# A change to a kernel

A Trainium2 kernel in raw Bass for eight cores. Each change is traced through the code before it is run; then its result is given, and at the end why.

## The inputs

The reference program's inputs, by name, type and shape, before any split over the cores:

~~~text
x: float32 [8, 256, 256]
ctx_2048: float32 [8, 1601, 256]
mask_BxS2_ff1: float32 [8, 1601]
L0_xattn_ln_w: float32 [256]
L0_xattn_ln_b: float32 [256]
L0_xattn_wq: float32 [2048, 256]
L0_xattn_wq_scale: float32 []
L0_xattn_q_in_scale: float32 [256]
L0_xattn_wqx: float32 [2048, 256]
L0_xattn_wqx_scale: float32 []
L0_xattn_qx_in_scale: float32 [256]
L0_xattn_wk: float32 [1024, 256]
L0_xattn_wk_scale: float32 []
L0_xattn_k_in_scale: float32 [256]
L0_xattn_wv: float32 [1024, 256]
L0_xattn_wv_scale: float32 []
L0_xattn_v_in_scale: float32 [256]
L0_xattn_w_kv_x: float32 [2048, 256]
L0_xattn_qln_w: float32 [128]
L0_xattn_qln_b: float32 [128]
L0_xattn_kln_w: float32 [128]
L0_xattn_kln_b: float32 [128]
L0_xattn_qxln_w: float32 [128]
L0_xattn_qxln_b: float32 [128]
L0_xattn_kxln_w: float32 [128]
L0_xattn_kxln_b: float32 [128]
L0_xattn_wproj: float32 [256, 4096]
L0_xattn_proj_w_scale: float32 []
L0_xattn_proj_in_scale: float32 []
L0_xattn_proj_smooth: float32 [4096]
L0_ffn_factors: float32 [8, 256, 256]
L0_ffn_bias: float32 [256]
L1_xattn_Wq: float32 [256, 256]
L1_xattn_bq: float32 [256]
L1_xattn_Wk: float32 [256, 256]
L1_xattn_bk: float32 [256]
L1_xattn_Wv: float32 [256, 256]
L1_xattn_bv: float32 [256]
L1_xattn_Wqf: float32 [64, 16]
L1_xattn_Wkf: float32 [64, 16]
L1_xattn_Wo: float32 [256, 256]
L1_xattn_bo: float32 [256]
L1_ffn_W_syn: float32 [1024, 256]
L1_ffn_b_syn: float32 [1024]
L1_ffn_W_out: float32 [256, 1024]
L1_ffn_b_out: float32 [256]
L1_ffn_gamma: float32 [256]
L1_ffn_beta: float32 [256]
~~~

## The kernel

This version passes the check below. Parts that the changes do not touch are left out, as marked.

~~~python
from contextlib import ExitStack
import concourse.bass as bass
from concourse import mybir
F32 = mybir.dt.float32
BF16 = mybir.dt.bfloat16
F16 = mybir.dt.float16
U16 = mybir.dt.uint16
U32 = mybir.dt.uint32
I32 = mybir.dt.int32
ALU = mybir.AluOpType
ACT = mybir.ActivationFunctionType
AX = mybir.AxisListType
CORES, P = 8, 128
S, H, T = 256, 256, 1601
NG, HPG, D = 8, 2, 128
ST, KC = S // P, H // P
# ... lines 17 to 20 left out
UNITS = 1 + HPG * ST
STEPS = NG * UNITS
TP = TT * P
WCOLS = (2 * HPG + 4) * D
WMAIN, WPROJ = KC * WCOLS, 2 * HPG * H
# ... lines 26 to 32 left out
LH, LD, LF = 16, 16, 64
VW = LD + 1
N = 1024
TOPK = int(N * (1.0 - 0.9))
TOPK_ROUNDS = -(-TOPK // 8)
VALUE_BITS = 31
SCALAR_BITS = 23
WARM, BUSY, LAST_ROUNDS = 6, [3, 3, 1, 1, 3], range(5, VALUE_BITS - SCALAR_BITS)
# ... lines 41 to 56 left out
def flat(ap):
    return ap.rearrange("p a b -> p (a b)")
def tile_rows(t):
    return P if t < TT - 1 else TAIL
class Seen:
    def __init__(self):
        self.n = {}
    def next(self, sem, by=1):
        self.n[id(sem)] = self.n.get(id(sem), 0) + by
        return self.n[id(sem)]
    def uses(self, sem):
        return self.next(sem) - 1
def build(nc, x, ctx_t, mask, wg, wp, cols, rows, ident_in, gamma, beta, factors, w_small, wf, wsyn, wout, bv_rows, out):
    es = ExitStack()
    with es:
# ... lines 72 to 75 left out
        def sem(name):
            return es.enter_context(nc.semaphore(name))
        ident, ones = sb("ident", [P, P]), sb("ones", [P, P])
# ... lines 79 to 87 left out
        b_syn_rows = sb("b_syn_rows", [P, N])
# ... lines 89 to 101 left out
        bd_sb = sb("bd_sb", [P, 2, 8 * LF])
# ... lines 103 to 115 left out
        proj_scale = sb("proj_scale", [P, NG])
        xres = sb("xres", [P, 3, ST, H])
        xn = sb("xn", [P, ST, H])
        xT_space = sb("xT_space", [P, KC * S])
        xT = xT_space[:].rearrange("p (k s) -> p k s", k=KC)
        bnst, mv = sb("bnst", [P, ST, 6]), sb("mv", [P, ST, 2])
        vare, rstd = sb("vare", [P, ST]), sb("rstd", [P, ST])
# ... lines 123 to 127 left out
        w16p = [sb(f"w16p{j}", [P, 2, WPROJ], F16) for j in range(2)]
# ... lines 129 to 146 left out
        fbf, fm = sb("fbf", [P, 2, S], BF16), sb("fm", [P, 2, S], BF16)
        fsum = xT_space[:, 0:S]
        kvT = xT_space[:, S:2 * S]
        catT = sb("catT", [P, 2, 2 * HPG, S], F16)
# ... lines 151 to 157 left out
        EARLY_LV = 2 * KC * H
# ... lines 159 to 162 left out
        syn_sb = w16m[0][:].rearrange("p a n -> p (a n)").bitcast(F32).rearrange("p (k n) -> p k n", k=KC)
        wout_sb = w16m[1][:].rearrange("p a n -> p (a n)").bitcast(F32).rearrange("p (c h) -> p c h", h=H)
        small_sb = wraw[0][:, 0:2 * KC * H].rearrange("p (m k h) -> p m k h", m=2, k=KC)
        fac_sb = wraw[1][:, 0:KC * H].rearrange("p (k h) -> p k h", k=KC)
        wdump = b_syn_rows[:].bitcast(BF16)
        gammav = wraw[0][:, 2 * KC * H:2 * KC * H + H]
        betav = wraw[0][:, 2 * KC * H + H:2 * KC * H + 2 * H]
        ffn_bias_rows, bo_rows = [wraw[0][:, 2 * KC * H + n * H:2 * KC * H + (n + 1) * H] for n in (2, 3)]
        b_out_rows = bvv
        facs = nat[:, 0:8 * KC * H].rearrange("p (r n) -> p r n", r=8)
        tern = [[kx16[:, 0].rearrange("p a n -> p (a n)").bitcast(F32)[:, 0:N],
                 v32[:, 0].rearrange("p t d -> p (t d)")[:, 0:N]], [nat[:, n * N:n * N + N] for n in range(2)]]
        magnitudes = kx16[:, 0].rearrange("p a n -> p (a n)")[:, 0:2 * N].bitcast(BF16)
# ... lines 176 to 181 stand in the diff
        den = sb("den", [P, ST * LH])
        m8 = sb("m8", [P, 8])
        bound = sb("bound", [P, 1])
        bound_bits = bound[:].bitcast(U16)
        lead, lead_next = sb("lead", [P, 1]), sb("lead_next", [P, 1])
        keys = zw[:, 0, :].bitcast(I32)
        count, step = sb("count", [P, 2]), sb("step", [P, 2])
        compared = [early[:, 24 * S:24 * S + N // 2].bitcast(BF16), pT_self[:].rearrange("p h t s -> p (h t s)")[:, 0:N // 2].bitcast(BF16)]
        yout = xn
        pS = ps("pS", [P, 4, 512])
        pT = [ps(f"pT{i}", [P, 512]) for i in range(2)]
        pO = ps("pO", [P, 512])
        pM = ps("pM", [P, 512])
        pS_all = pS[:, :, :].rearrange("p a b -> p (a b)")
        early_in, small_in, late_in = sem("early_in"), sem("small_in"), sem("late_in")
        ctx_in = [sem(f"ctx_in{k}") for k in range(KC)]
        bd_in, mask_in, syn_in, fac_in, out_sent = sem("bd_in"), sem("mask_in"), sem("syn_in"), sem("fac_in"), sem("out_sent")
        raw_in = [sem(f"raw{j}_in") for j in range(2)]
        NEARLY, NLATE = 3, 7
        pool_ok = sem("pool_ok")
        s_full, sc_full, s_free = sem("s_full"), sem("sc_full"), sem("s_free")
        t_full, t_free = [sem(f"t{i}_full") for i in range(2)], [sem(f"t{i}_free") for i in range(2)]
        kv_full, lv_full, o_full, r_full, o_free = sem("kv_full"), sem("lv_full"), sem("o_full"), sem("r_full"), sem("o_free")
        f_full, f_free = sem("f_full"), sem("f_free")
        m_full, p_full, m_free, x_free = sem("m_full"), sem("p_full"), sem("m_free"), sem("x_free")
        xvar_ready, xrstd_ready, xn_ready = sem("xvar_ready"), sem("xrstd_ready"), sem("xn_ready")
        xT_ready, xs_ready, xq_ready = sem("xT_ready"), sem("xs_ready"), sem("xq_ready")
        lsquares_ready, lsquares_full, ltop_ready, lroot_ready = [sem(n) for n in ("lsquares_ready", "lsquares_full", "ltop_ready", "lroot_ready")]
        ctx_top_ready, ctx_top_full, tops_ready, tops_full = [sem(n) for n in ("ctx_top_ready", "ctx_top_full", "tops_ready", "tops_full")]
        ctx_scaled, ctx_hi, ctx_ready = sem("ctx_scaled"), sem("ctx_hi"), sem("ctx_ready")
        small_ready, lscale_ready, ln16_ready = sem("small_ready"), sem("lscale_ready"), sem("ln16_ready")
        lk_ready, lkf_ready, lkf_used, lv_ready = sem("lk_ready"), sem("lkf_ready"), sem("lkf_used"), sem("lv_ready")
        w_scaled, w_hi, w_made, w_used = sem("w_scaled"), sem("w_hi"), sem("w_made"), sem("w_used")
        squares_ready, squares_full, wtop_ready = sem("squares_ready"), sem("squares_full"), sem("wtop_ready")
        nat_in, var_ready, norm_ready = sem("nat_in"), sem("var_ready"), sem("norm_ready")
        staged, lo_made = sem("staged"), sem("lo_made")
        max_ready, exp_done, p_ready = sem("max_ready"), sem("exp_done"), sem("p_ready")
        fq_in, fq_ready, cat_ready = sem("fq_in"), sem("fq_ready"), sem("cat_ready")
        diag_ready = sem("diag_ready")
        abs_ready, abs_scaled, fac_ready = sem("abs_ready"), sem("abs_scaled"), sem("fac_ready")
# ... lines 222 to 227 stand in the diff
        def operand(j, n):
            if n < 13:
                lo, w = [(0, 512), (512, 512), (1024, 256)][n - 10]
                return [qk16[:, j, a, lo:lo + w] for a in range(2)], w
            lo, w = 512 * (n - 13), 512 if n < 16 else P
            return [kx16[:, j, a, lo:lo + w] for a in range(2)], w
        def chunks(u):
            return [(0, 4), (4, 8)] if u == 0 else [(lo, min(lo + 4, TT)) for lo in range(0, TT, 4)]
        def turned(u, c):
            if u == 0:
                return pT[c % 2][:], flat(pT_self[:, c])
# ... lines 239 to 284 left out
        def _(sp_):
            def load_package(p):
                if p >= 2:
                    sp_.wait_ge(w_made, p - 1)
# ... lines 289 to 292 left out
            for dst, src in [(xres[:, 0, :, :], x.rearrange("(s p) h -> p s h", p=P)), (colv[:], cols), (ident[:], ident_in)]:
                sp_.dma_start(dst, src).then_inc(early_in, 16)
# ... lines 295 to 297 left out
            for dst, src in [(bvv[:], bv_rows), (mask_sb[:], mask)]:
                sp_.dma_start(dst, src).then_inc(mask_in, 16)
            for p in range(1, PACKAGES):
                load_package(p)
            sp_.wait_ge(w_used, NG)
            sp_.dma_start(syn_sb, wsyn).then_inc(syn_in, 16)
            sp_.dma_start(wout_sb, wout).then_inc(syn_in, 16)
            for n, m in enumerate((0, 3)):
                sp_.dma_start(small_sb[:, n, :, :], w_small[:, m, :, :]).then_inc(late_in, 16)
            sp_.dma_start(gammav, gamma).then_inc(late_in, 16)
            sp_.dma_start(betav, beta).then_inc(late_in, 16)
            sp_.dma_start(wraw[0][:, 2 * KC * H + 2 * H:2 * KC * H + 4 * H], rows[:, 0:2 * H]).then_inc(late_in, 16)
            sp_.dma_start(b_out_rows[:], rows[:, 2 * H:3 * H]).then_inc(late_in, 16)
            sp_.dma_start(b_syn_rows[:], rows[:, 3 * H:3 * H + N]).then_inc(late_in, 16)
            sp_.wait_ge(lo_made, 7 * NG)
# ... lines 313 to 318 left out
        def _(pool):
            seen = Seen()
            def x_rsqrt(s0=0, s1=ST):
                pool.wait_ge(xvar_ready, seen.next(xvar_ready))
                pool.tensor_tensor(vare[:, s0:s1], mv[:, s0:s1, 1], eps_col[:, s0:s1], ALU.add)
                pool.drain()
                pool.tensor_tensor(rstd[:, s0:s1], vare[:, s0:s1], half_col[:, s0:s1], ALU.pow).then_inc(xrstd_ready, 1)
            def normalise(batch):
                rows_, stats, n = [(nat[:, 0:ST * 5 * D].rearrange("p (r d) -> p r d", d=D), mv_q, ST * 5),
                                   (kn[:, 0:BATCH_A], mv_k[:, 0:BATCH_A], BATCH_A),
                                   (kn[:, BATCH_A:TT], mv_k[:, BATCH_A:TT], TT - BATCH_A)][batch]
                pool.wait_ge(var_ready, seen.next(var_ready))
# ... lines 331 to 335 left out
                pool.tensor_tensor(rows_, rows_, rstd_n[:, 0:n].unsqueeze(2).to_broadcast([P, n, D]), ALU.mult).then_inc(norm_ready, 1)
            def low_part(j, n):
                pool.wait_ge(staged, seen.next(staged))
                k = seen.n[id(staged)] - 1
                o, w = operand(j, n)
                pool.tensor_tensor(o[1], stage[:, k % 2, 0:w], o[0], ALU.subtract).then_inc(lo_made, 1)
            def round_outputs():
                k = seen.next(fq_ready) - 1
                g, h = divmod(k, 4)
                pool.wait_ge(fq_ready, k + 1)
                pool.tensor_tensor(fsum, fbf[:, k % 2, :], fm[:, k % 2, :], ALU.add)
                pool.drain()
                pool.tensor_tensor(catT[:, g % 2, h, :], fsum, fm[:, k % 2, :], ALU.subtract).then_inc(cat_ready, 1)
                pool.drain()
            def bound_by_bits():
                pool.memset(lead[:], 0.5 - 2.0 ** -(SCALAR_BITS + 1))
                pool.drain().then_inc(bound_ready, 1)
                for n in range(SCALAR_BITS):
# ... lines 354 to 356 left out
                    pool.tensor_scalar(lead[:], count[:, 0:1], N - 2 * TOPK + 1.0, lead_next[:], ALU.is_le, ALU.add).then_inc(bound_ready, 1)
# ... lines 358 to 377 left out
            normalise(1)
            low_part(0, 11)
            normalise(2)
            low_part(0, 13)
            for U in range(STEPS + 2):
# ... lines 383 to 389 stand in the diff
                    normalise(0)
                for slot in range(4):
                    for n, g in items_at(U, slot):
                        if n >= 10:
                            low_part(g % 2, n)
                if r == 4:
                    for _ in outputs_done:
                        round_outputs()
                if r == 2 and more:
                    normalise(1)
                if r == 3 and more:
                    normalise(2)
            for _ in range(2):
                for s in range(ST):
                    x_rsqrt(s, s + 1)
# ... lines 405 to 415 stand in the diff
        def _(act):
            seen = Seen()
            def copy(o, i, scale=1.0):
                return act.activation(o, i, ACT.Copy, scale=scale)
            def item(n, G, slot=0):
                j = G % 2
                bank, free = item_bank(slot, n)
                act.wait_ge(m_full, seen.next(m_full))
                if n < 2:
                    copy(flat(qn[:, n, 0:2, :]), bank[:, 0:256], gsp[:, j, 0:1])
                    i = copy(flat(qn[:, n, 2:4, :]), bank[:, 256:512], gsp[:, j, 1:2])
                    i.then_inc(free, 1)
                elif n == 2:
                    kv_ = bank.rearrange("p (s c) -> p s c", s=ST)
                    copy(qn[:, :, 4, :], kv_[:, :, 0:D], gsp[:, j, 2:3])
                    copy(v32[:, G % VALUES, TT:TT + ST, :], kv_[:, :, D:2 * D]).then_inc(free, 1)
                elif n < 10:
# ... lines 433 to 436 left out
                    copy(v32[0:m, G % VALUES, t:t + k, :], kv_[:, :, D:2 * D]).then_inc(free, 1)
                else:
# ... lines 439 to 443 left out
                    act.activation(stage[:, k % 2, 0:w], bank[:, 0:w], ACT.Identity, bias=ln16[:, 4 + c:5 + c],
                                   scale=ln16[:, c:c + 1]).then_inc(free, 1)
# ... lines 446 to 450 left out
            def weight_squares(p, cols):
# ... lines 452 to 455 left out
                for c in cols:
                    if c < 2 and p < NG:
                        part = [main[:, :, 0:6 * D], main[:, :, 6 * D:8 * D]][c]
# ... lines 459 to 466 left out
            def exps(U):
# ... lines 468 to 476 left out
                i.then_inc(s_free, 1)
                act.drain().then_inc(exp_done, 1)
            def take_turned(U, which):
                u = U % UNITS
                for c in range(len(chunks(u))):
                    if c // 2 == which:
                        full = seen.next(t_full[c % 2])
                        if not turned_by_vector(c):
                            src, dst = turned(u, c)
                            act.wait_ge(t_full[c % 2], full)
                            copy(dst, src).then_inc(t_free[c % 2], 1)
            def outputs(U, late):
                for g, h in finished_at(U, late):
                    k = seen.next(o_full) - 1
                    act.wait_ge(o_full, k + 1)
                    if k >= 2:
                        act.wait_ge(fq_ready, k - 1)
                    if h < 2:
                        copy(fq[:, k % 2, :], pO[:, 0:S], cat_scale[:, g, h:h + 1]).then_inc(o_free, 1)
# ... lines 496 to 498 left out
            def ternary(w, which, stages):
                inverse = absum[:, 2 + which:3 + which]
                work = [(ACT.Identity, dict(scale=inverse, bias=round_cols[:, 0:1])), (ACT.Identity, dict(bias=round_cols[:, 1:2])),
                        (ACT.Sign, {})]
                for n in stages:
                    func, kw = work[n]
                    for half in range(2):
                        dst = tern[which][half]
                        act.activation(dst, dst if n else w[:, half * N:half * N + N], func, **kw)
                    act.drain()
                if stages[-1] == len(work) - 1:
                    act.sem_inc(tern_made, 1)
            def x_transposed():
                for s in range(ST):
                    act.wait_ge(t_full[s], seen.next(t_full[s]))
                    copy(xT[:, :, s * P:s * P + P], pT[s][:, 0:KC * P].rearrange("p (k s) -> p k s", k=KC)).then_inc(t_free[s], 1)
# ... lines 515 to 517 left out
            for h in range(8):
                act.dma_start(bd_sb[LD * h:LD * h + LD, :, LF * h:LF * h + LF], wf).then_inc(bd_in, 16)
# ... lines 520 to 525 left out
            act.wait_ge(t_full[0], seen.next(t_full[0]))
# ... lines 527 to 536 left out
            for c in range(4):
                act.wait_ge(s_full, seen.next(s_full))
# ... lines 539 to 542 left out
                i.then_inc(s_free, 1)
# ... lines 544 to 548 left out
            for t in range(TT + 2):
                if t < TT:
# ... lines 551 to 554 left out
                    act.activation(lkfb[t % 2][0:m, :].rearrange("p (o r n) -> p r o n", o=KC, r=4),
                                   pS[0:m, :, 0:S].rearrange("p r (o n) -> p r o n", o=KC), ACT.Relu).then_inc(f_free, 1)
# ... lines 557 to 572 left out
            for U in range(STEPS + 1):
                G, r = divmod(U, UNITS)
                turns = 0 < U <= STEPS
# ... lines 576 to 580 left out
                if U < STEPS and r not in EXPS_LATE:
                    exps(U)
                for n, g in items_at(U, 1):
                    item(n, g, 1)
                if U < STEPS and r in EXPS_LATE:
                    exps(U)
# ... lines 587 to 593 stand in the diff
                if 0 < U < STEPS:
                    take_turned(U - 1, 1)
                for n, g in items_at(U, 3):
                    item(n, g, 3)
                if r in (1, 2) and G + 3 < PACKAGES:
                    weight_squares(G + 3, [[0], [1, 2]][r - 1])
                if G == NG - 1 and r == 1:
                    act.wait_ge(syn_in, 16 * 2)
                    for n, w in enumerate((syn_sb, wout_sb)):
# ... lines 603 to 609 stand in the diff
            ternary(flat(wout_sb), 1, [2])
            x_transposed()
            for o in range(KC):
# ... lines 613 to 622 stand in the diff
            for n in range(SCALAR_BITS):
                act.wait_ge(bound_ready, n + 1)
                act.activation(compared[0], keys, ACT.Sign, bias=lead[:], scale=-(2.0 ** -(SCALAR_BITS - n)), accum_out=count[:, 0:1])
                act.drain().then_inc(counted, 1)
            for f in range(4):
                act.wait_ge(t_full[f % 2], seen.next(t_full[f % 2]))
                s = 1 - f // 2
                act.activation(hidT[:, 4 * (f % 2):4 * (f % 2) + 4, s * P:s * P + P],
                               pT[f % 2][:].rearrange("p (c s) -> p c s", c=4), ACT.Relu).then_inc(t_free[f % 2], 1)
                act.drain().then_inc(hidT_ready, 1)
        @block.tensor
        def _(pe):
            seen = Seen()
            turned_at = {}
            def reuse(free):
                before = seen.uses(free)
                if before:
                    pe.wait_ge(free, before)
            def product(o, pairs, first=True, last=True, lax=False):
                for n, (a, b) in enumerate(pairs):
                    i = pe.matmul(o, a, b, start=first and n == 0, stop=last and n == len(pairs) - 1, skip_group_check=lax)
                return i
# ... lines 645 to 652 left out
            def item(n, G, slot=0, in_use=False):
# ... lines 654 to 656 left out
                if n == 0:
                    pe.wait_ge(w_made, G + 1)
                if n in (10, 13, 15):
                    pe.wait_ge(norm_ready, 3 * G + {10: 1, 13: 2, 15: 3}[n])
                bank, free = item_bank(slot, n)
                if in_use:
                    pe.wait_ge(s_free, seen.n[id(s_free)])
# ... lines 664 to 734 left out
            def outputs(U, late):
                for g, h, part, after in outputs_at(U):
# ... lines 737 to 748 left out
                    else:
                        tiles = {HALF[0]: range(0, TT // 2), HALF[1]: range(TT // 2, TT)}.get(part, range(TT))
                        i = product(pO[:, s0 * P:s1 * P], [(v32[0:tile_rows(t), g % VALUES, t, :],
                                                            pT_cross[0:tile_rows(t), h - 2, t, s0 * P:s1 * P])
                                                           for t in tiles], first=part != HALF[1], last=part != HALF[0])
                        if part not in (HALF[0], TILE[0]):
                            pe.wait_ge(diag_ready, 2 * HPG * g + 2 * (h - 2) + ST)
                            for s in range(ST):
                                i = pe.matmul(pO[:, S + s * P:S + s * P + P], ones[:], diag[:, 2 * (h - 2) + s, :], start=True, stop=True,
                                              skip_group_check=True)
                    if part not in (HALF[0], TILE[0]):
                        i.then_inc(o_full, 1)
            def project(g):
                pe.wait_ge(cat_ready, 4 * (g + 1))
                pe.wait_ge(w_made, g + 3)
                reuse(m_free)
                wp_ = w16p[g % 2][:].rearrange("p a (c h) -> p a c h", h=H)
                for s in range(ST):
# ... lines 767 to 772 stand in the diff
                for _ in range(n):
                    pe.matmul(pS[:, 3, :] if bank is None else bank, ident[:], bd_sb[:, 1, :], start=True, stop=True)
            def turn_tiles(ready):
                for s in range(ST):
                    pe.wait_ge(ready, seen.next(ready))
                    reuse(t_free[s])
# ... lines 779 to 790 stand in the diff
            pe.matmul(pM[:, 0:2], ones[:], lsquares[:], start=True, stop=True).then_inc(lsquares_full, 1)
            pe.wait_ge(xn_ready, seen.next(xn_ready))
            turn_x(xn)
            pe.wait_ge(ctx_top_ready, 1)
            pe.matmul(pO[:, 0:1], ones[:], wmax[:, 0, 0:1], start=True, stop=True).then_inc(ctx_top_full, 1)
            pe.wait_ge(bd_in, 16 * 8)
            stay_busy(WARM)
            pe.wait_ge(small_ready, 1)
            for c in range(4):
                if seen.next(s_free) > 2:
                    pe.wait_ge(s_free, c - 1)
                n = min(512, T - 512 * c)
                pe.wait_ge(ctx_ready, min(c, 2) + 1)
                for o in range(KC):
                    i = product(pS[:, 2 * (c % 2) + o, 0:n], [ab for k in range(KC) for ab in three(
                        [small16[:, a, 0, k, o * P:o * P + P] for a in range(2)], [ctx16[:, a, k, 512 * c:512 * c + n] for a in range(2)])])
                i.then_inc(s_full, 1)
            pe.wait_ge(tops_ready, 1)
            pe.matmul(pM[:, 0:16], ones[:], wmax[:, 2:4, :].rearrange("p k c -> p (k c)"), start=True, stop=True).then_inc(tops_full, 1)
# ... lines 810 to 860 left out
            for U in range(STEPS + 1):
# ... lines 862 to 872 left out
                if U == STEPS:
                    turn(U - 1, 1)
                outputs(U, 1)
                if U in (0, 2):
                    stay_busy(2, pT[1][:], t_free[1])
                for n, g in items_at(U, 2):
                    item(n, g, 2, in_use=r != 0 and U < STEPS)
                if 0 < U < STEPS:
                    turn(U - 1, 1)
                if r == 4 and 1 <= G < NG - 1:
                    project(G - 1)
                for n, g in items_at(U, 3):
                    item(n, g, 3)
                if U == 0:
                    turn_key_values()
                if G == NG - 1 and r == 2:
                    pe.wait_ge(abs_ready, 1)
# ... lines 890 to 899 stand in the diff
            stay_busy(BUSY[1])
            turn_tiles(xn_ready)
            reuse(s_free)
            seen.next(s_free)
            for s in range(ST):
                pe.wait_ge(xT_ready, seen.next(xT_ready))
                for o in range(KC):
                    i = product(pS[:, 2 + o, s * P:s * P + P], [(small_sb[:, 0, k, o * P:o * P + P], xT[:, k, s * P:s * P + P]) for k in range(KC)])
# ... lines 908 to 920 stand in the diff
            reuse(s_free)
            for s in range(ST):
# ... lines 923 to 930 stand in the diff
            turn_tiles(xn_ready)
            pe.wait_ge(syn_ready, 1)
            reuse(s_free)
# ... lines 934 to 941 stand in the diff
                    stay_busy(2 if n == 0 and k < TOPK_ROUNDS - 1 else 1)
                for f in range(2):
                    pe.wait_ge(hid_ready, 2 * n + f + 1)
                    reuse(t_free[f])
                    for c in range(4):
                        i = pe.transpose(pT[f][:, c * P:c * P + P], zw[:, s, (4 * f + c) * P:(4 * f + c + 1) * P], ident[:])
                    i.then_inc(t_full[f], 1)
                pe.wait_ge(wout_ready, 1)
                bank, free = [(pO, o_free), (pM, m_free)][n]
                reuse(free)
                y = bank[:, 0:H]
                for c in range(N // P):
                    if c % 4 == 0:
                        pe.wait_ge(hidT_ready, 2 * n + c // 4 + 1)
                    i = pe.matmul(y, hidT[:, c, s * P:s * P + P], wout_sb[:, c, :], start=(c == 0), stop=(c == N // P - 1))
                i.then_inc(y_full, 1)
        @block.vector
        def _(dve):
            seen = Seen()
            def ts(o, i, s1, op0, s2=None, op1=None):
                if op1 is None:
                    return dve.tensor_scalar(o, i, s1, None, op0)
                return dve.tensor_scalar(o, i, s1, s2, op0, op1)
            def statistics_x(src):
# ... lines 966 to 970 left out
                dve.drain().then_inc(xvar_ready, 1)
# ... lines 972 to 974 left out
            def apply_x(src, dst):
                dve.wait_ge(xrstd_ready, seen.next(xrstd_ready))
# ... lines 977 to 1019 left out
            def split_weights(p, piece=None, hi_by_scalar=False, last=True):
# ... lines 1021 to 1031 left out
                if last:
                    dve.drain().then_inc(w_made, 1)
            def statistics(batch):
                rows_, st, m_ = [([qn[:, s, h, :] for s in range(ST) for h in range(5)], bnst_q, mv_q),
                                 ([kn[:, t, :] for t in range(BATCH_A)], bnst_k[:, 0:BATCH_A], mv_k[:, 0:BATCH_A]),
                                 ([kn[:, t, :] for t in range(BATCH_A, TT)], bnst_k[:, BATCH_A:TT], mv_k[:, BATCH_A:TT])][batch]
                dve.wait_ge(nat_in, seen.next(nat_in))
# ... lines 1039 to 1054 left out
            def probabilities(U):
# ... lines 1056 to 1060 left out
                if u == 0:
                    for v in range(n):
                        part = xp[:, b, v * S:v * S + S]
                        i = ts(part, part, rinv[:, b, v:v + 1], ALU.mult)
                    i.then_inc(p_ready, 1)
                else:
                    if U > UNITS:
                        dve.wait_ge(o_full, 4 * (U // UNITS - 1) + (u - 1) // 2 + 3)
                    ts(diag[:, u - 1, :], ident[:], rinv[:, b, 0:1], ALU.mult).then_inc(diag_ready, 1)
            def take_turned(U, which):
                u = U % UNITS
                for c in range(len(chunks(u))):
                    if c // 2 == which:
                        full = seen.next(t_full[c % 2])
                        if turned_by_vector(c):
                            src, dst = turned(u, c)
                            dve.wait_ge(t_full[c % 2], full)
                            dve.tensor_copy(dst, src).then_inc(t_free[c % 2], 1)
            def exponents(dst, src):
                ts(dst.bitcast(U16), src.bitcast(U16), 0x7F80, ALU.bitwise_and)
                dve.drain()
                return ts(dst, dst, 2.0 ** -6, ALU.max, 1.5 * 2.0 ** 20, ALU.mult)
            def quantise(U, late):
                for g, h in finished_at(U, late):
                    k = seen.next(fq_in) - 1
                    dve.wait_ge(fq_in, k + 1)
                    if h >= 2:
                        dve.tensor_tensor(fq[:, k % 2, :], pO[:, S:2 * S], fraw[:, k % 2, :], ALU.mult).then_inc(o_free, 1)
                        dve.drain()
                    if k >= 2:
# ... lines 1091 to 1097 stand in the diff
                    i = dve.scalar_tensor_tensor(out=xres[:, 0, s, :], in0=pM[:, s * H:s * H + H], scalar=proj_scale[:, g:g + 1],
                                                 in1=xres[:, 0, s, :], op0=ALU.mult, op1=ALU.add)
                i.then_inc(m_free, 1)
            dve.wait_ge(early_in, 16 * NEARLY)
            dve.wait_ge(pool_ok, 1)
            layernorm(xres[:, 0, :, :], xn)
            statistics_x(xn)
# ... lines 1105 to 1108 left out
            ts(ltop[:], pM[:, 0:2], TINY, ALU.max).then_inc(ltop_ready, 1)
            apply_x(xn, xn)
            dve.sem_inc(xn_ready, 1)
# ... lines 1112 to 1128 left out
            def small_parts(c):
# ... lines 1130 to 1132 left out
                dve.scalar_tensor_tensor(out=lo, in0=stage[:, c, :], scalar=linv[:, 2 + c:3 + c], in1=hi,
                                         op0=ALU.mult, op1=ALU.subtract).then_inc(small_ready, 1)
# ... lines 1135 to 1152 left out
            def fp8_tokens(c):
# ... lines 1154 to 1160 left out
                dve.tensor_tensor(flat(xq[:, c, :, :]), fsum0, fm0[:, c, :], ALU.subtract).then_inc(xq_ready, 1)
# ... lines 1162 to 1192 left out
            def linear_values(t):
                m = tile_rows(t)
                dve.wait_ge(lv_full, t + 1)
                dve.scalar_tensor_tensor(out=lv[0:m, t, :, 0:LD], in0=pO[0:m, 0:H].rearrange("p (h c) -> p h c", h=LH),
                                         scalar=lscale[0:m, 1:2], in1=bvv[0:m, :].rearrange("p (h c) -> p h c", h=LH),
                                         op0=ALU.mult, op1=ALU.add).then_inc(o_free, 1)
# ... lines 1199 to 1230 left out
            def key_value_blocks():
                dve.wait_ge(kvT_full, 1)
                for n in range(2):
                    turned_ = pO[n * LF:n * LF + LF, 0:2 * P].rearrange("p (q c) -> p q c", c=32)[:, :, 0:VW]
                    i = dve.tensor_copy(kvbd[n * LF:n * LF + LF, :, n * VW:n * VW + VW], turned_)
                i.then_inc(o_free, 1)
                dve.drain().then_inc(kvbd_ready, 1)
            def sum_factors():
                dve.wait_ge(fac_in, 16)
                facf = flat(fac_sb)
                dve.tensor_tensor(facf, facs[:, 0, :], facs[:, 1, :], ALU.add)
                for n in range(2, 8):
                    dve.drain()
                    dve.tensor_tensor(facf, facf, facs[:, n, :], ALU.add)
                dve.drain()
                ts(facf, facf, 8.0 ** -0.5, ALU.mult)
                dve.drain().then_inc(fac_ready, 1)
            def ternary_less(w, which):
                dve.wait_ge(tern_made, which + 1)
                for half in range(2):
                    part = w[:, half * N:half * N + N]
# ... lines 1252 to 1262 stand in the diff
                turns = 0 < U <= STEPS
                if U < STEPS:
                    maxima(U)
                if r == 0 and G < NG:
                    weight_root(G + 2, pS[:, 2, 0:3])
                if U == 0:
# ... lines 1269 to 1271 left out
                if U == STEPS:
                    sum_factors()
                quantise(U, 0)
                if r == 0 and G < NG:
                    package_scales(G + 2)
                if r in PIECES and G < NG:
                    split_weights(G + 2, PIECES[r], last=r == 4)
# ... lines 1279 to 1291 left out
                if G == NG - 1 and r == 2:
                    dve.wait_ge(p_full, seen.next(p_full))
                    ts(absum[:, 0:2], pM[:, 0:2], 1.0 / (N * H), ALU.mult).then_inc(m_free, 1)
                    dve.drain()
                    ts(absum[:, 2:4], absum[:, 0:2], 1e-8, ALU.add)
# ... lines 1297 to 1299 left out
            def normed(src, s):
                dve.bn_stats(bnst[:, s, :], src[:, s, :])
                dve.drain()
                dve.bn_aggr(mv[:, s, :], bnst[:, s, :])
                dve.drain().then_inc(xvar_ready, 1)
            def apply_norm(src):
                for s in range(ST):
                    dve.wait_ge(xrstd_ready, seen.next(xrstd_ready))
                    ts(xn[:, s, :], src[:, s, :], mv[:, s, 0:1], ALU.subtract, rstd[:, s:s + 1], ALU.mult)
                    dve.drain().then_inc(xn_ready, 1)
            def add_rows(dst, src, rows_):
# ... lines 1311 to 1338 stand in the diff
                num = pS[:, s, 0:LH * VW].rearrange("p (h c) -> p h c", h=LH)
                ts(den_[:, s, :], num[:, :, LD], 1e-8, ALU.add)
                dve.drain()
                dve.reciprocal(den_[:, s, :], den_[:, s, :])
                dve.drain()
                i = dve.tensor_tensor(xn[:, s, :].rearrange("p (h c) -> p h c", h=LH), num[:, :, 0:LD],
                                      den_[:, s, :].unsqueeze(2).to_broadcast([P, LH, LD]), ALU.mult)
# ... lines 1346 to 1367 stand in the diff
                dve.max(m8[:], left)
                dve.drain().then_inc(round_done, 1)
                if r < TOPK_ROUNDS - 1:
# ... lines 1371 to 1376 stand in the diff
            dve.drain()
            for bit in reversed(range(VALUE_BITS - SCALAR_BITS)):
                dve.tensor_scalar(compared[1], z[:, 0, :], bound[:], None, ALU.is_ge, ALU.add, accum_out=count[:, 1:2])
                dve.drain()
                ts(step[:, 1:2], count[:, 1:2], TOPK - 0.5, ALU.is_lt, -float(1 << bit), ALU.mult)
                dve.drain().then_inc(round_done, 1)
                dve.scalar_tensor_tensor(out=bound_bits[:, 0:1], in0=bound_bits[:, 0:1], scalar=float((1 << bit) >> 1), in1=step[:, 1:2],
                                         op0=ALU.add, op1=ALU.add)
                dve.drain()
            hidden(0, bound[:])
            for n, s in enumerate((1, 0)):
                y = xres[:, 0, s, :]
                dve.wait_ge(y_full, n + 1)
                dve.tensor_tensor(y, (pO if n == 0 else pM)[:, 0:H], xres[:, 1, s, :], ALU.add)
                dve.drain()
                dve.bn_stats(bnst[:, s, :], y)
                dve.drain()
                dve.bn_aggr(mv[:, s, :], bnst[:, s, :])
                dve.drain().then_inc(xvar_ready, 1)
                ts(y, y, mv[:, s, 0:1], ALU.subtract)
                dve.drain()
                dve.wait_ge(xrstd_ready, seen.next(xrstd_ready))
                dve.scalar_tensor_tensor(out=y, in0=y, scalar=rstd[:, s:s + 1], in1=gammav, op0=ALU.mult, op1=ALU.mult)
                dve.drain()
                dve.tensor_tensor(yout[:, s, :], y, xres[:, 2, s, :], ALU.add).then_inc(out_ready, 1)
# ... lines 1402 to 1446 left out
~~~

## The check

Each version is built for the chip and then run in the instruction-level simulator with its race detector on. The run must end, and the outputs must be finite and agree with the reference within bounds. A version can fail by a data race, a semaphore race, a deadlock, NaN or inf, wrong values, a read of memory that it has not written, or a refusal by the build. The simulator fills memory that was never written with NaN and refuses most reads of bytes that still belong to an earlier tile.

## Change 1, to the kernel above

~~~diff
--- before.py
+++ after.py
@@ -176,6 +176,7 @@
         lqT = stage[:, :, 0:S]
         big = early
         lqf = big[:, 0:8 * S].rearrange("p (a s) -> p a s", a=8)
+        lqf4 = big[:, 0:8 * S].rearrange("p (o r s) -> p o r s", o=KC, r=4)
         hidT = big[:, 8 * S:16 * S].rearrange("p (a s) -> p a s", a=8)
         z = big[:, 16 * S:16 * S + ST * N].rearrange("p (s n) -> p s n", s=ST)
         zw = xp[:, :, 0:N]
@@ -222,6 +223,7 @@
         tern_made, syn_ready, wout_ready = sem("tern_made"), sem("syn_ready"), sem("wout_ready")
         lq_ready, lqf_ready, kvbd_ready, att_ready = sem("lq_ready"), sem("lqf_ready"), sem("kvbd_ready"), sem("att_ready")
         kvT_ready, kvT_full = sem("kvT_ready"), sem("kvT_full")
+        xres_ready, cat_last, lqf_full = sem("xres_ready"), sem("cat_last"), sem("lqf_full")
         z_full, hid_ready, hidT_ready, out_ready = sem("z_full"), sem("hid_ready"), sem("hidT_ready"), sem("out_ready")
         keys_ready, counted, bound_ready, round_done = sem("keys_ready"), sem("counted"), sem("bound_ready"), sem("round_done")
         y_full = sem("y_full")
@@ -383,7 +385,7 @@
                 G, r = divmod(U, UNITS)
                 more = G + 1 < NG
                 outputs_done = finished_at(U - 1, 0) + finished_at(U - 1, 1) if U else []
-                if r != 4:
+                if r != 4 and U <= STEPS:
                     for _ in outputs_done:
                         round_outputs()
                 if r == 1 and more:
@@ -405,11 +407,6 @@
             for s in range(ST):
                 x_rsqrt(s, s + 1)
             bound_by_bits()
-            pool.wait_ge(xn_ready, 1 + 3 * ST)
-            pool.wait_ge(late_in, 16 * NLATE)
-            for s in range(ST):
-                pool.tensor_tensor(xres[:, 2, s, :], xres[:, 2, s, :], betav, ALU.add)
-            pool.drain()
             x_rsqrt(1, 2)
             x_rsqrt(0, 1)
         @block.scalar
@@ -587,7 +584,7 @@
                 if U == STEPS:
                     take_turned(U - 1, 1)
                     act.wait_ge(abs_scaled, 1)
-                    ternary(flat(syn_sb), 0, range(2))
+                    ternary(flat(syn_sb), 0, [0])
                 outputs(U, 1)
                 for n, g in items_at(U, 2):
                     item(n, g, 2)
@@ -603,7 +600,7 @@
                         act.activation(magnitudes, flat(w), ACT.Abs, accum_out=absum[:, 4 + n:5 + n])
                         act.drain()
                     act.sem_inc(abs_ready, 1)
-            ternary(flat(syn_sb), 0, [2])
+            ternary(flat(syn_sb), 0, [1, 2])
             act.wait_ge(fac_ready, 1)
             ternary(flat(wout_sb), 1, range(2))
             x_transposed()
@@ -613,10 +610,9 @@
                 act.wait_ge(s_full, seen.next(s_full))
                 act.activation(lqT[:, o, :], pS[:, 2 + o, 0:S], ACT.Identity, bias=col["bq"][:, o:o + 1]).then_inc(s_free, 1)
                 act.drain().then_inc(lq_ready, 1)
-            for o in range(KC):
-                act.wait_ge(s_full, seen.next(s_full))
-                act.activation(flat(lqf[:, 4 * o:4 * o + 4, :]), flat(pS[:, 2 * o:2 * o + 2, :]), ACT.Relu).then_inc(s_free, 1)
-                act.drain().then_inc(lqf_ready, 1)
+            act.wait_ge(lqf_full, 1)
+            act.activation(lqf4[:, :, 0:2], pS[:, 0:2, :].rearrange("p r (o s) -> p o r s", o=KC), ACT.Relu).then_inc(s_free, 1)
+            act.drain().then_inc(lqf_ready, 1)
             x_transposed()
             x_transposed()
             act.wait_ge(keys_ready, 1)
@@ -767,6 +763,20 @@
                     i = product(pM[:, s * H:s * H + H], [(catT[:, g % 2, c, s * P:s * P + P], wp_[:, a, c, :])
                                                          for c in range(2 * HPG) for a in range(2)])
                 i.then_inc(p_full, 1)
+            def project_last(g):
+                wp_ = w16p[g % 2][:].rearrange("p a (c h) -> p a c h", h=H)
+                last = 2 * HPG - 1
+                def heads(s, part):
+                    return product(pS[:, s, 0:H], [(catT[:, g % 2, c, s * P:s * P + P], wp_[:, a, c, :]) for c in part for a in range(2)],
+                                   first=part[0] == 0, last=part[-1] == last, lax=True)
+                reuse(s_free)
+                pe.wait_ge(cat_ready, 4 * g + last)
+                pe.wait_ge(w_made, g + 3)
+                for s in range(ST):
+                    heads(s, range(last))
+                pe.wait_ge(cat_last, 1)
+                for s in range(ST):
+                    heads(s, [last]).then_inc(p_full, 1)
             def stay_busy(n, bank=None, free=s_free):
                 if id(free) in seen.n:
                     pe.wait_ge(free, seen.n[id(free)])
@@ -779,12 +789,17 @@
                     for k in range(KC):
                         i = pe.transpose(pT[s][:, k * P:k * P + P], xn[:, s, k * P:k * P + P], ident[:])
                     i.then_inc(t_full[s], 1)
+            def carry(src, more=()):
+                for s in range(ST):
+                    pe.wait_ge(xres_ready, seen.next(xres_ready))
+                    bank, free = [(pO, o_free), (pM, m_free)][s]
+                    reuse(free)
+                    product(bank[:, 0:H], [(ident[:], a) for a in (xres[:, src, s, :], *more)], last=False, lax=True)
             def by_tokens(weights):
                 for s in range(ST):
                     pe.wait_ge(xT_ready, seen.next(xT_ready))
-                    bank, free = [(pO, o_free), (pM, m_free)][s]
-                    reuse(free)
-                    product(bank[:, 0:H], [(xT[:, k, s * P:s * P + P], weights[:, k, :]) for k in range(KC)]).then_inc(r_full, 1)
+                    product([pO, pM][s][:, 0:H], [(xT[:, k, s * P:s * P + P], weights[:, k, :]) for k in range(KC)],
+                            first=False, lax=True).then_inc(r_full, 1)
             pe.wait_ge(early_in, 16 * NEARLY)
             pe.wait_ge(pool_ok, 1)
             pe.wait_ge(lsquares_ready, 1)
@@ -890,10 +905,9 @@
                     reuse(m_free)
                     pe.matmul(pM[:, 0:2], ones[:], absum[:, 4:6], start=True, stop=True).then_inc(p_full, 1)
             project(NG - 2)
-            stay_busy(1)
-            project(NG - 1)
-            stay_busy(BUSY[0])
+            project_last(NG - 1)
             pe.wait_ge(late_in, 16 * NLATE)
+            carry(0, [ffn_bias_rows])
             turn_tiles(xn_ready)
             pe.wait_ge(fac_ready, 1)
             by_tokens(fac_sb)
@@ -908,13 +922,13 @@
                     if s == ST - 1:
                         i.then_inc(s_full, 1)
             for p in range(LH // 2):
-                if p % 4 == 0:
-                    pe.wait_ge(lq_ready, p // 4 + 1)
-                    seen.next(s_free)
-                i = pe.matmul(pS[:, p // 2, (p % 2) * S:(p % 2) * S + S], bd_sb[:, 0, (p % 4) * P:(p % 4) * P + P], lqT[:, p // 4, :],
-                              start=True, stop=True)
-                if p % 4 == 3:
-                    i.then_inc(s_full, 1)
+                o, r = divmod(p, 4)
+                if p == 0:
+                    pe.wait_ge(lq_ready, KC)
+                    seen.next(s_free, 2)
+                i = pe.matmul(pS[:, r, o * S:o * S + S], bd_sb[32 * r:32 * r + 32, 0, r * P:r * P + P], lqT[32 * r:32 * r + 32, o, :],
+                              start=True, stop=True, skip_group_check=True)
+            i.then_inc(lqf_full, 1)
             stay_busy(BUSY[2], pM[:], m_free)
             pe.wait_ge(kvbd_ready, 1)
             pe.wait_ge(lqf_ready, 2)
@@ -923,8 +937,7 @@
                 for p in range(LH // 2):
                     i = pe.matmul(pS[:, s, p * 2 * VW:(p + 1) * 2 * VW], lqf[:, p, s * P:s * P + P], kvbd[:, p, :], start=True, stop=True)
                 i.then_inc(sc_full, 1)
-            for _ in range(BUSY[3]):
-                pe.matmul(pS[:, 3, :], ident[:], bd_sb[:, 1, :], start=True, stop=True)
+            carry(1)
             turn_tiles(att_ready)
             by_tokens(small_sb[:, 1])
             stay_busy(BUSY[4])
@@ -934,8 +947,7 @@
             for s in range(ST):
                 pe.wait_ge(xT_ready, seen.next(xT_ready))
                 for c in range(2):
-                    i = product(pS[:, 2 * s + c, :], [(xT[:, k, s * P:s * P + P], syn_sb[:, k, 512 * c:512 * c + 512]) for k in range(KC)])
-                i.then_inc(z_full, 1)
+                    product(pS[:, 2 * s + c, :], [(xT[:, k, s * P:s * P + P], syn_sb[:, k, 512 * c:512 * c + 512]) for k in range(KC)]).then_inc(z_full, 1)
             for n, s in enumerate((1, 0)):
                 for k in range(TOPK_ROUNDS) if n == 0 else LAST_ROUNDS:
                     pe.wait_ge(round_done, n * TOPK_ROUNDS + k + 1)
@@ -1091,7 +1103,14 @@
                         dve.wait_ge(cat_ready, k - 1)
                     ts(fbf[:, k % 2, :], fq[:, k % 2, :], FP8_MAX, ALU.min, -FP8_MAX, ALU.max)
                     dve.drain()
-                    exponents(fm[:, k % 2, :], fbf[:, k % 2, :]).then_inc(fq_ready, 1)
+                    i = exponents(fm[:, k % 2, :], fbf[:, k % 2, :])
+                    if U < STEPS or not late:
+                        i.then_inc(fq_ready, 1)
+                    else:
+                        dve.drain()
+                        dve.tensor_tensor(kvT, fbf[:, k % 2, :], fm[:, k % 2, :], ALU.add)
+                        dve.drain()
+                        dve.tensor_tensor(catT[:, g % 2, h, :], kvT, fm[:, k % 2, :], ALU.subtract).then_inc(cat_last, 1)
             def accumulate(g):
                 dve.wait_ge(p_full, seen.next(p_full))
                 for s in range(ST):
@@ -1252,11 +1271,12 @@
                     dve.scalar_tensor_tensor(out=tern[which][half], in0=tern[which][half], scalar=absum[:, which:which + 1], in1=part,
                                              op0=ALU.mult, op1=ALU.subtract)
                 dve.drain()
-            def straight_through(w, which, done):
-                for half in range(2):
+            def straight_through(w, which, halves, done=None):
+                for half in halves:
                     part = w[:, half * N:half * N + N]
-                    dve.tensor_tensor(part, part, tern[which][half], ALU.add)
-                dve.drain().then_inc(done, 1)
+                    i = dve.tensor_tensor(part, part, tern[which][half], ALU.add)
+                if done is not None:
+                    dve.drain().then_inc(done, 1)
             for U in range(STEPS + 1):
                 G, r = divmod(U, UNITS)
                 more = G + 1 < NG
@@ -1311,28 +1331,38 @@
                 for s in range(ST):
                     dve.tensor_tensor(dst[:, s, :], src[:, s, :], rows_[:], ALU.add)
                 dve.drain()
-            def residual(dst, src):
-                for s in range(ST):
-                    bank, free = [(pO, o_free), (pM, m_free)][s]
+            def residual(dst, rows_):
+                banks = [(pO[:, 0:H], o_free), (pM[:, 0:H], m_free)]
+                for s, (bank, free) in enumerate(banks):
                     dve.wait_ge(r_full, seen.next(r_full))
-                    dve.tensor_tensor(xres[:, dst, s, :], bank[:, 0:H], xres[:, src, s, :], ALU.add).then_inc(free, 1)
+                    dve.bn_stats(bnst[:, s, :], bank)
                     dve.drain()
-                    normed(xres[:, dst], s)
-                apply_norm(xres[:, dst])
+                    dve.bn_aggr(mv[:, s, :], bnst[:, s, :])
+                    dve.drain().then_inc(xvar_ready, 1)
+                for s, (bank, free) in enumerate(banks):
+                    dve.wait_ge(xrstd_ready, seen.next(xrstd_ready))
+                    ts(xn[:, s, :], bank, mv[:, s, 0:1], ALU.subtract, rstd[:, s:s + 1], ALU.mult)
+                    dve.drain().then_inc(xn_ready, 1)
+                for s, (bank, free) in enumerate(banks):
+                    dve.tensor_tensor(xres[:, dst, s, :], bank, rows_, ALU.add).then_inc(free, 1)
+                dve.drain().then_inc(xres_ready, ST)
             accumulate(NG - 2)
-            ternary_less(flat(syn_sb), 0)
-            accumulate(NG - 1)
-            dve.drain()
             for s in range(ST):
+                dve.wait_ge(p_full, seen.next(p_full))
+                i = dve.scalar_tensor_tensor(out=xres[:, 0, s, :], in0=pS[:, s, 0:H], scalar=proj_scale[:, NG - 1:NG],
+                                             in1=xres[:, 0, s, :], op0=ALU.mult, op1=ALU.add)
+                if s == ST - 1:
+                    i.then_inc(s_free, 1)
+                dve.drain().then_inc(xres_ready, 1)
                 normed(xres[:, 0], s)
             apply_norm(xres[:, 0])
             dve.wait_ge(late_in, 16 * NLATE)
-            add_rows(xres[:, 0, :, :], xres[:, 0, :, :], ffn_bias_rows)
-            residual(1, 0)
-            add_rows(xres[:, 1, :, :], xres[:, 1, :, :], bo_rows)
-            straight_through(flat(syn_sb), 0, syn_ready)
-            ternary_less(flat(wout_sb), 1)
-            straight_through(flat(wout_sb), 1, wout_ready)
+            residual(1, bo_rows)
+            ternary_less(flat(syn_sb), 0)
+            dve.wait_ge(lqf_full, 1)
+            ts(lqf4[:, :, 2:4], pS[:, 2:4, :].rearrange("p r (o s) -> p o r s", o=KC), 0.0, ALU.max).then_inc(s_free, 1)
+            dve.drain().then_inc(lqf_ready, 1)
+            straight_through(flat(syn_sb), 0, range(2), syn_ready)
             den_ = den[:].rearrange("p (s h) -> p s h", s=ST)
             for s in range(ST):
                 dve.wait_ge(sc_full, STEPS + 1 + s)
@@ -1346,22 +1376,27 @@
                 if s == ST - 1:
                     i.then_inc(s_free, 1)
                 dve.drain().then_inc(att_ready, 1)
-            residual(2, 1)
+            residual(2, betav)
             add_rows(xres[:, 1, :, :], xn, b_out_rows)
-            def biased(s):
-                dve.wait_ge(z_full, s + 1)
-                i = dve.tensor_tensor(z[:, s, :], flat(pS[:, 2 * s:2 * s + 2, :]), b_syn_rows[:], ALU.add)
-                if s == ST - 1:
-                    i.then_inc(s_free, 1)
-                dve.drain()
+            ternary_less(flat(wout_sb), 1)
+            def biased(s, key=False):
+                for c in range(2):
+                    dve.wait_ge(z_full, 2 * s + c + 1)
+                    half = slice(512 * c, 512 * c + 512)
+                    i = dve.tensor_tensor(z[:, s, half], pS[:, 2 * s + c, :], b_syn_rows[:, half], ALU.add)
+                    if s == ST - 1 and c == 1:
+                        i.then_inc(s_free, 1)
+                    dve.drain()
+                    if key:
+                        ts(keys[:, half], z[:, 0, half].bitcast(I32), VALUE_BITS - SCALAR_BITS, ALU.arith_shift_right)
             def hidden(s, least):
                 for f in range(2):
                     lo, hi = f * N // 2, (f + 1) * N // 2
                     dve.scalar_tensor_tensor(out=zw[:, s, lo:hi], in0=z[:, s, lo:hi], scalar=least, in1=z[:, s, lo:hi],
                                              op0=ALU.is_ge, op1=ALU.mult).then_inc(hid_ready, 1)
-            biased(0)
-            ts(keys, z[:, 0, :].bitcast(I32), VALUE_BITS - SCALAR_BITS, ALU.arith_shift_right)
+            biased(0, key=True)
             dve.drain().then_inc(keys_ready, 1)
+            straight_through(flat(wout_sb), 1, [0])
             biased(1)
             for r in range(TOPK_ROUNDS):
                 left = z[:, 1, :] if r == 0 else zw[:, 1, :]
@@ -1371,6 +1406,7 @@
                     dve.match_replace(zw[:, 1, :], m8[:], left, -3.0e38)
                     dve.drain()
             hidden(1, m8[:, (TOPK - 1) % 8:(TOPK - 1) % 8 + 1])
+            straight_through(flat(wout_sb), 1, [1], wout_ready)
             dve.wait_ge(bound_ready, SCALAR_BITS + 1)
             LOW = VALUE_BITS - SCALAR_BITS
             ts(bound[:].bitcast(U32), lead[:], 2.0 ** LOW, ALU.mult, 2.0 ** (LOW - 1), ALU.add)
~~~

### Trace

1. Hunks in order.
 - `lqf4`: an `(o r s)` view of `early[:, 0:8*S]`.
 - New semaphores `xres_ready`, `cat_last`, `lqf_full`.
 - Pool: no `round_outputs` at U = STEPS+1; the `betav` additions and their waits on `xn_ready` and `late_in` go.
 - Scalar: `ternary` on `syn_sb` split [0] / [1, 2]; one Relu over PSUM banks 0 and 1 replaces two.
 - Tensor: `project_last` in `pS` banks 0, 1; `carry` opens groups in `pO`, `pM`; `by_tokens` continues them; `stay_busy(1)`, `BUSY[0]` and `BUSY[3]` go; lq features use 32-row operands; `z_full` counts 4.
 - Vector: the last head is rounded through `kvT`; `straight_through` takes halves; `residual` reads PSUM; the tail is reordered; `accumulate(NG-1)` is replaced by a loop over `pS`; `biased` works by halves and makes keys.

2. Last rounding. STEPS = 4*5 = 20. Pool now stops rounding after U = 20, which handles what finished at 19. Vector at U = 20 with `late` true skips `fq_ready` and increments `cat_last`. `project_last(3)` waits `cat_ready` for 4*3+3 = 15, then `cat_last` for 1. This balances if exactly one head finishes at (20, late) and none at (20, early). `finished_at` is left out. Head 3's last unit is U = 19, turned at U = 20, consistent with one late head. For k = 15, `cat_ready >= 14` protects `fbf[:, 1]` and `fm[:, 1]`, last read for k = 13. Scalar for k = 15 needs `fq_ready >= 14`. Nothing printed needs 16.

3. Is `kvT` free? It is `xT_space[:, S:2*S]`; Pool's `fsum` is `[0:S]`, so k = 14 on Pool and k = 15 on Vector do not overlap. Scalar writes `xT` only after `t_full`, which PE raises after both `cat_ready >= 15` and `cat_last`. Vector drains between the dependent lines. `catT[:, 1]` was last read by `project(1)` at U = 14, before the PE output that led to this head. Closed.

4. `project_last` in PSUM. `reuse(s_free)` waits for all earlier uses. Bank 0 gets heads 0..2 with start, then bank 1; head 3 continues each without start. Only one group lives in each bank. The first `p_full` lets Vector read bank 0 while PE writes bank 1. Vector gives `s_free` once, matching one `reuse`. `stay_busy(BUSY[1])` uses bank 3 after waiting for that count.

5. Vector around the same place. The old order was `accumulate(NG - 2)`, `ternary_less(...)` ending in `dve.drain()`, `accumulate(NG - 1)`, `dve.drain()`. The new order is `accumulate(NG - 2)` and at once the loop. By hand:
 - a: stt writes `xres[:, 0, 0, :]` from `pM`;
 - b: stt writes `xres[:, 0, 1, :]`, then increments `m_free`;
 - c: `dve.wait_ge(p_full, ...)`;
 - d: stt with `in1=xres[:, 0, s, :]`, s = 0, reads and writes a's bytes.
 `accumulate` has no drain, and its full body is printed.

6. Could c order a before d? The `p_full` for s = 0 comes from `heads(0, [last])`. PE waited there for `s_free`, `cat_ready`, `w_made` and `cat_last`. `project_last` never waits for `m_free`; `cat_last` comes from `quantise` at U = 20, before a. `project(NG-2)` waited on `m_free` only for an older use. PE next waits for `m_free` in `carry`, after d's `xres_ready`. So c carries nothing about a's completion. For s = 1 the s = 0 pass supplies `dve.drain().then_inc(xres_ready, 1)`, so that pair is ordered. The s = 0 pair is not.

7. Does Vector's own queue order it? The Trainium skill's VectorE page says that the pipeline flush after each op does not make a same-engine read-after-write safe. It also says that one intervening op removed the staleness measured, and b intervenes. That is an observed timing effect, not an order that a race detector sees. Here the write at a and the read at d have no drain or semaphore wait on a between them. The suspicion stands.

8. Carried groups. `carry(0, [ffn_bias_rows])` waits for `late_in`, each `xres_ready`, and `o_free` / `m_free`. Identity times `xres[0]` plus identity times bias starts `pO` or `pM`; `by_tokens` adds with start false. Only `turn_tiles` into `pT` runs between. `residual` takes statistics from bank s, applies rstd, then writes `xres[1] = bank + bo_rows` and increments `xres_ready` by 2, to 4; `carry(1)` waits for 3 and 4. The 2 is unusual on a compute engine; the skill's overview says that compute semaphores step by 1, while nothing printed shows a refusal. The sums match the old ones: bias after the first norm's input, bo after the second, betav into `xres[2]`. Vector waited for `late_in` before the last two of these.

9. `stay_busy(BUSY[2], pM[:], m_free)` writes `pM` after `residual(1)` freed it and before `carry(1)` opens a group with start, so no open sum is cleared.

10. 32-row features. For r = 0..3, `bd_sb[32r:32r+32, 0, rP:rP+P]` holds heads 2r and 2r+1 (16 rows, 64 columns each). Output bank is r, half o, so different row tiles never share a bank here; the skill's PSUM page says that they cannot access the same bank at the same time. Start positions 0/32/64/96 are the legal ones. p = 4 clears only bits in bank 0; the data of p = 0 stays. Matmuls end in program order, so one `lqf_full` covers all eight. `lq_ready >= 2` frees banks 2, 3. Scalar reads 0, 1 and Vector reads 2, 3; `s_free` gains 2, matching `seen.next(s_free, 2)`, and `lqf_ready >= 2` needs both.

11. Tail. `tern_made` is 1 after syn [1, 2] and 2 after wout [2]; Vector waits in that order, each later than before. `z_full` goes 1..4 against `2*s+c+1`. Keys are drained before `keys_ready`. `straight_through` on half 0, then half 1 with a drain, raises `wout_ready` before PE uses `wout_sb`. Pool still does six single-row rsqrt steps for three norms, then the bound. No waiting cycle is visible.

12. Ranking. The undrained pair in steps 5 to 7 exists on every schedule and comes first in the tail. The increment by 2 and the omitted `finished_at` are weaker doubts. The forecast is a data race on `xres[:, 0, 0, :]`, written by `accumulate(NG - 2)` and read by the first stt of the new loop.

Verdict before the run: it fails with a data race (chance of passing: 27 in 100).

### Result

The version failed with a data race.

~~~text
RaceCondition: Single-core race (core 0)
READ(xres) without proper synchronization with prior op WRITE(xres) which is DVE instruction #1101, but this READ is only synchronized with DVE instructions through #1100.
Prior Instruction I-7748 : DVE TensorScalarPtr wait:S[p_full]>=8 out=[dt.float32@xres_set:[[1536, 128], [1, 256]]] in=[dt.float32@pM_set:[[512, 128], [1, 256]], dt.float32@proj_scale_set+6:[[8, 128], [1, 1]], dt.float32@xres_set:[[1536, 128], [1, 256]]] op0=AluOpType.mult reverse0=False op1=AluOpType.add reverse1=False apply_transpose=False is_tensor_scalar_addr=False is_scalar_tensor_tensor=True is_tensor_tensor_scan=False negate_second_output=False 
Current Instruction I-7751 : DVE TensorScalarPtr wait:S[p_full]>=9 out=[dt.float32@xres_set:[[1536, 128], [1, 256]]] in=[dt.float32@pS_set:[[2048, 128], [1, 256]], dt.float32@proj_scale_set+7:[[8, 128], [1, 1]], dt.float32@xres_set:[[1536, 128], [1, 256]]] op0=AluOpType.mult reverse0=False op1=AluOpType.add reverse1=False apply_transpose=False is_tensor_scalar_addr=False is_scalar_tensor_tensor=True is_tensor_tensor_scan=False negate_second_output=False 
~~~

## Trying a fix

Steps 5 to 7 found this: I-7748 (#1101, `p_full` >= 8) is a, from `accumulate(NG - 2)`, and I-7751 (`p_full` >= 9) is d, both on `xres` offset 0. Synchronisation reaches only #1100; a drain before the new loop covers both rows.

~~~diff
--- before.py
+++ after.py
@@ -1348,4 +1348,5 @@
                 dve.drain().then_inc(xres_ready, ST)
             accumulate(NG - 2)
+            dve.drain()
             for s in range(ST):
                 dve.wait_ge(p_full, seen.next(p_full))
~~~

The drain completes both writes of `accumulate(NG - 2)` before the first read in the loop, and changes no semaphore count. In the printed tail, other same-engine reads follow a drain. The run already reached `p_full` >= 9, so the `cat_last` handover probably balances. The remaining risk is a second fault later, in the carried PSUM groups, the 32-row operands or an omitted wait; those counts agree on recounting, so a pass is likely. Chance of passing: 85 in 100.

The patched version passed the check.

The run confirms that the race is gone and that no second fault shows in the simulator; the patched version was not run on a chip. The patch cures the fault. It keeps every line of the change. The same drain at the end of `accumulate` would also serve. Whether the `cat_last` handover balances depends on the left-out `finished_at`; the pass bears it out in the simulator.

## Why change 1 failed

The rule, from the message, is that program order on the Vector queue does not order a read after a write. Before the change, `ternary_less(flat(syn_sb), 0)` stood between the two accumulations and ended in `dve.drain()`; the change moves it past `residual(1, bo_rows)`. A second order went too: `project(NG - 1)` called `reuse(m_free)`, so its `p_full` came after the `m_free` increment at the end of `accumulate(NG - 2)`. `project_last` writes `pS` and waits for `s_free` instead, so its `p_full` follows from neither update. Harm on a chip is unclear (not run), since the s = 1 update lies between the write and the read.

The trace in hindsight. The forecast was right. Steps 5 to 7 decided it, and they hold.
Step 2 is false in "STEPS = 4*5 = 20". The code has `NG, HPG, D = 8, 2, 128`, so STEPS is 8*5 = 40. Its `project_last(3)` is `project_last(7)`, waiting for `cat_ready` 31; k = 13 and k = 15 are k = 29 and k = 31; "U = 19" is 39; the counts 14 and 16 are 30 and 32.
Step 3 inherits this: k = 14 is k = 30, "`project(1)` at U = 14" is `project(5)` at U = 34, and "`cat_ready >= 15`" is 31. Step 6's "`quantise` at U = 20" is U = 40. The arguments survive the correction.
Step 2 also leaned on the left-out `finished_at`. The patched version's pass settles, for the simulator, that doubt and the increment by `ST`, which that version keeps.

To carry over. When a block is moved from between two Vector updates of the same buffer, check whether its closing `dve.drain()` ordered them, and whether any remaining wait follows from the first update's completion. A change of buffer on another engine can remove such a wait as well, as the step from `m_free` to `s_free` did here.
